# Per-head output layernorm of the gated delta-rule attention: the statistics stage in `post`

A Trainium2 kernel in Tile, reviewed for correctness before it was run.

## The reference

~~~python
import numpy as np
import jax
import jax.numpy as jnp
def _softmax(x, axis=-1):
    return jax.nn.softmax(x, axis=axis)
def _gelu(x):
    return jax.nn.gelu(x, approximate=True)
def _silu(x):
    return jax.nn.silu(x)
def _sigmoid(x):
    return jax.nn.sigmoid(x)
def _layernorm(x, axis=-1, eps=1e-05):
    m = jnp.mean(x, axis=axis, keepdims=True)
    v = jnp.var(x, axis=axis, keepdims=True)
    return (x - m) / jnp.sqrt(v + eps)
def _scatter_add(tgt, idx, src, axis=0):
    return tgt.at[idx].add(src)
def _segment_sum(src, seg, n):
    return jax.ops.segment_sum(src, seg, n)
kernel_name = 'mk_seq_preln_d1_jaxref_r8_a7adba'
def setup_inputs(seed: int=0):
    np.random.seed(seed)
    _w = jnp.asarray
    def _L0_attn_setup():
        import jax, jax.numpy as jnp
        import numpy as np
        B, T, H, D, HID, K = (2, 64, 16, 128, 256, 4)
        SCALE = D ** (-0.5)
        LN_EPS = 1e-05
        def _dwconv_causal(x, w, b):
            xt = jnp.transpose(x, (0, 2, 1))
            out = jax.lax.conv_general_dilated(xt, w[:, None, :], window_strides=(1,), padding=[(K - 1, 0)], feature_group_count=w.shape[0])
            return jnp.transpose(out, (0, 2, 1)) + b
        def _delta_scan(q, k, v, a, beta):
            ks = k * SCALE
            xs = tuple((jnp.moveaxis(z, 1, 0) for z in (q, ks, v, a, beta)))
            def step(S, t):
                q_t, k_t, v_t, a_t, b_t = t
                y = jnp.einsum('bhvk,bhk->bhv', S, k_t)
                err = y - v_t
                S = a_t[..., None] * S - (b_t[..., None] * err)[..., None] * k_t[:, :, None, :]
                o = jnp.einsum('bhvk,bhk->bhv', S, q_t)
                return (S, o)
            S0 = jnp.zeros((q.shape[0], H, D, D), q.dtype)
            _, o = jax.lax.scan(step, S0, xs)
            return jnp.moveaxis(o, 0, 1)
        key = jax.random.key(seed)
        ks = jax.random.split(key, 16)
        p = lambda k, shape, s=0.02: jax.random.normal(k, shape, jnp.float32) * s
        return {'x': jax.random.normal(ks[0], (B, T, HID), jnp.float32), 'Wq': p(ks[1], (HID, H * D)), 'Wk': p(ks[2], (HID, H * D)), 'Wv': p(ks[3], (HID, H * D)), 'Wa': p(ks[4], (HID, H * D)), 'ba': jnp.zeros((H * D,), jnp.float32), 'Wb': p(ks[5], (HID, H)), 'bb': jnp.zeros((H,), jnp.float32), 'Wg': p(ks[6], (HID, H * D)), 'Wo': p(ks[7], (H * D, HID)), 'qconv_w': p(ks[8], (H * D, K), 0.2), 'qconv_b': jnp.zeros((H * D,), jnp.float32), 'kconv_w': p(ks[9], (H * D, K), 0.2), 'kconv_b': jnp.zeros((H * D,), jnp.float32), 'vconv_w': p(ks[10], (H * D, K), 0.2), 'vconv_b': jnp.zeros((H * D,), jnp.float32), 'ln_g': jnp.ones((D,), jnp.float32), 'ln_b': jnp.zeros((D,), jnp.float32)}
    _L0_attn_in = _L0_attn_setup()
    def _L0_ffn_setup():
        import jax, jax.numpy as jnp
        import numpy as np
        TOPK = 2
        N_EXPERTS = 8
        ROUTE_SCALE = 1.0
        key = jax.random.key(seed)
        ks = jax.random.split(key, 7)
        B, T, C = (4, 256, 256)
        H = 176
        HS = 352
        E = N_EXPERTS
        s = 0.02
        return {'x': jax.random.normal(ks[0], (B, T, C), jnp.float32), 'gate_w': jax.random.normal(ks[1], (E, C), jnp.float32) * s, 'gate_bias': jnp.zeros((E,), jnp.float32), 'shared_gw': jax.random.normal(ks[2], (2 * HS, C), jnp.float32) * s, 'shared_dw': jax.random.normal(ks[3], (C, HS), jnp.float32) * s, 'up_w': jax.random.normal(ks[4], (E, 2 * H, C), jnp.float32) * s, 'down_w': jax.random.normal(ks[5], (E, C, H), jnp.float32) * s}
    _L0_ffn_in = _L0_ffn_setup()
    _d = {'L0_attn_x': _L0_attn_in['x'], 'L0_attn_Wq': _L0_attn_in['Wq'], 'L0_attn_Wk': _L0_attn_in['Wk'], 'L0_attn_Wv': _L0_attn_in['Wv'], 'L0_attn_Wa': _L0_attn_in['Wa'], 'L0_attn_ba': _L0_attn_in['ba'], 'L0_attn_Wb': _L0_attn_in['Wb'], 'L0_attn_bb': _L0_attn_in['bb'], 'L0_attn_Wg': _L0_attn_in['Wg'], 'L0_attn_Wo': _L0_attn_in['Wo'], 'L0_attn_qconv_w': _L0_attn_in['qconv_w'], 'L0_attn_qconv_b': _L0_attn_in['qconv_b'], 'L0_attn_kconv_w': _L0_attn_in['kconv_w'], 'L0_attn_kconv_b': _L0_attn_in['kconv_b'], 'L0_attn_vconv_w': _L0_attn_in['vconv_w'], 'L0_attn_vconv_b': _L0_attn_in['vconv_b'], 'L0_attn_ln_g': _L0_attn_in['ln_g'], 'L0_attn_ln_b': _L0_attn_in['ln_b'], 'L0_ffn_gate_w': _L0_ffn_in['gate_w'], 'L0_ffn_gate_bias': _L0_ffn_in['gate_bias'], 'L0_ffn_shared_gw': _L0_ffn_in['shared_gw'], 'L0_ffn_shared_dw': _L0_ffn_in['shared_dw'], 'L0_ffn_up_w': _L0_ffn_in['up_w'], 'L0_ffn_down_w': _L0_ffn_in['down_w']}
    _x0 = _d['L0_attn_x']
    _d['L0_attn_x'] = jax.random.normal(jax.random.fold_in(jax.random.key(seed), 1), (1, 2048, 256), dtype=_x0.dtype)
    del _x0
    return _d
def reference(L0_attn_x, L0_attn_Wq, L0_attn_Wk, L0_attn_Wv, L0_attn_Wa, L0_attn_ba, L0_attn_Wb, L0_attn_bb, L0_attn_Wg, L0_attn_Wo, L0_attn_qconv_w, L0_attn_qconv_b, L0_attn_kconv_w, L0_attn_kconv_b, L0_attn_vconv_w, L0_attn_vconv_b, L0_attn_ln_g, L0_attn_ln_b, L0_ffn_gate_w, L0_ffn_gate_bias, L0_ffn_shared_gw, L0_ffn_shared_dw, L0_ffn_up_w, L0_ffn_down_w):
    def _L0_attn_ref(x, Wq, Wk, Wv, Wa, ba, Wb, bb, Wg, Wo, qconv_w, qconv_b, kconv_w, kconv_b, vconv_w, vconv_b, ln_g, ln_b):
        import jax, jax.numpy as jnp
        import numpy as np
        B, T, H, D, HID, K = (2, 64, 16, 128, 256, 4)
        SCALE = D ** (-0.5)
        LN_EPS = 1e-05
        def _dwconv_causal(x, w, b):
            xt = jnp.transpose(x, (0, 2, 1))
            out = jax.lax.conv_general_dilated(xt, w[:, None, :], window_strides=(1,), padding=[(K - 1, 0)], feature_group_count=w.shape[0])
            return jnp.transpose(out, (0, 2, 1)) + b
        def _delta_scan(q, k, v, a, beta):
            ks = k * SCALE
            xs = tuple((jnp.moveaxis(z, 1, 0) for z in (q, ks, v, a, beta)))
            def step(S, t):
                q_t, k_t, v_t, a_t, b_t = t
                y = jnp.einsum('bhvk,bhk->bhv', S, k_t)
                err = y - v_t
                S = a_t[..., None] * S - (b_t[..., None] * err)[..., None] * k_t[:, :, None, :]
                o = jnp.einsum('bhvk,bhk->bhv', S, q_t)
                return (S, o)
            S0 = jnp.zeros((q.shape[0], H, D, D), q.dtype)
            _, o = jax.lax.scan(step, S0, xs)
            return jnp.moveaxis(o, 0, 1)
        b, t, _ = x.shape
        q = jax.nn.silu(_dwconv_causal(x @ Wq, qconv_w, qconv_b)).reshape(b, t, H, D)
        k = jax.nn.silu(_dwconv_causal(x @ Wk, kconv_w, kconv_b)).reshape(b, t, H, D)
        v = jax.nn.silu(_dwconv_causal(x @ Wv, vconv_w, vconv_b)).reshape(b, t, H, D)
        a = jax.nn.sigmoid(x @ Wa + ba).reshape(b, t, H, D)
        beta = jax.nn.sigmoid(x @ Wb + bb)
        o = _delta_scan(q, k, v, a, beta)
        mu = jnp.mean(o, axis=-1, keepdims=True)
        var = jnp.mean(jnp.square(o - mu), axis=-1, keepdims=True)
        o = (o - mu) * jax.lax.rsqrt(var + LN_EPS) * ln_g + ln_b
        g = jax.nn.sigmoid(x @ Wg).reshape(b, t, H, D)
        o = (o * g).reshape(b, t, H * D)
        return o @ Wo
    def _L0_ffn_ref(x, gate_w, gate_bias, shared_gw, shared_dw, up_w, down_w):
        import jax, jax.numpy as jnp
        import numpy as np
        TOPK = 2
        N_EXPERTS = 8
        ROUTE_SCALE = 1.0
        B, T, C = x.shape
        xf = x.reshape(-1, C)
        yg = xf @ shared_gw.T
        y, g = jnp.split(yg, 2, axis=-1)
        shared = jax.nn.silu(g) * y @ shared_dw.T
        scores = jax.nn.sigmoid(xf @ gate_w.T)
        _, topk_idx = jax.lax.top_k(scores + gate_bias, TOPK)
        w = jnp.take_along_axis(scores, topk_idx, axis=-1)
        w = w / jnp.sum(w, axis=-1, keepdims=True) * ROUTE_SCALE
        out = jnp.zeros_like(xf)
        for e in range(N_EXPERTS):
            we = jnp.sum(jnp.where(topk_idx == e, w, 0.0), axis=-1)
            gu = xf @ up_w[e].T
            g_e, u_e = jnp.split(gu, 2, axis=-1)
            h = jax.nn.silu(g_e) * u_e
            out = out + h @ down_w[e].T * we[:, None]
        return (shared + out).reshape(B, T, C)
    x = L0_attn_x
    x = x + _L0_attn_ref(_layernorm(x, axis=-1), L0_attn_Wq, L0_attn_Wk, L0_attn_Wv, L0_attn_Wa, L0_attn_ba, L0_attn_Wb, L0_attn_bb, L0_attn_Wg, L0_attn_Wo, L0_attn_qconv_w, L0_attn_qconv_b, L0_attn_kconv_w, L0_attn_kconv_b, L0_attn_vconv_w, L0_attn_vconv_b, L0_attn_ln_g, L0_attn_ln_b)
    x = x + _L0_ffn_ref(_layernorm(x, axis=-1), L0_ffn_gate_w, L0_ffn_gate_bias, L0_ffn_shared_gw, L0_ffn_shared_dw, L0_ffn_up_w, L0_ffn_down_w)
    return x
_drawn_inputs = setup_inputs
def setup_inputs(seed=0):
    import zlib
    import numpy as np
    out = dict(_drawn_inputs(seed))
    spreads = {'L0_attn_ba': (0.0, 0.8),
     'L0_attn_bb': (0.0, 0.8),
     'L0_attn_qconv_b': (0.0, 0.1),
     'L0_attn_kconv_b': (0.0, 0.1),
     'L0_attn_vconv_b': (0.0, 0.1),
     'L0_attn_ln_g': (1.0, 0.6),
     'L0_attn_ln_b': (0.0, 0.1),
     'L0_ffn_gate_bias': (0.0, 0.8)}
    factors = {'L0_attn_Wa': 8.0,
     'L0_attn_Wb': 7.834,
     'L0_attn_Wg': 5.087,
     'L0_ffn_gate_w': 8.0,
     'L0_ffn_shared_gw': 2.861,
     'L0_ffn_shared_dw': 2.866,
     'L0_ffn_up_w': 5.732,
     'L0_ffn_down_w': 5.741}
    for name, (base, spread) in spreads.items():
        noise = np.random.default_rng([zlib.crc32(name.encode()), seed]).standard_normal(out[name].shape)
        drawn = base * np.exp(spread * noise) if base else spread * noise
        out[name] = jnp.asarray(drawn.astype(out[name].dtype))
    for name, factor in factors.items():
        out[name] = (out[name] * factor).astype(out[name].dtype)
    return out
~~~

## The kernel before

This version gave wrong values:

~~~text
output 0 (1, 2048, 256): relative error 2.161e-01 (under 2e-2 is asked for); farthest at (0, 1577, 101): 6.5977864265441895 for -6.761082649230957
~~~

~~~python
import math
from contextlib import ExitStack
import numpy as np
import concourse.bass as bass
import concourse.tile as tile
from concourse import bacc as _bacc, bass_utils as _bass_utils, mybir as _mybir
from concourse.masks import make_identity
F32 = _mybir.dt.float32
F32R = _mybir.dt.float32r
AF = _mybir.ActivationFunctionType
ALU = _mybir.AluOpType
AX = _mybir.AxisListType
PSUM = bass.MemoryType.PSUM
DRAM = bass.MemoryType.DRAM
P = 128
H = 16
HID = 256
SC = 64
BT = 4
NBK = SC // BT
NE = 8
EH = 176
SH = 352
EPS = 1e-5
def bc(ap, axis, n):
    u = ap.unsqueeze(axis)
    s = list(u.shape)
    s[axis] = n
    return u.broadcast_to(s)
class Kern:
    def __init__(self, tc, a, out, T):
        self.tc, self.nc, self.a, self.out, self.T = tc, tc.nc, a, out, T
        self.NT = T // P
        self.NSC = T // SC
        self.TB = min(512, T)
        self.NTB = T // self.TB
    def run(self):
        with ExitStack() as ctx:
            tc, nc = self.tc, self.nc
            self.cpool = ctx.enter_context(tc.tile_pool(name="const", bufs=1))
            dram = ctx.enter_context(tc.tile_pool(name="scr", bufs=1, space=DRAM))
            NSC = self.NSC
            self.kqd = dram.tile([NSC, P, 2, H, SC], F32, name="kqd")
            self.vd = dram.tile([NSC, P, H, SC], F32, name="vd")
            self.ad = dram.tile([NSC, P, H, SC], F32, name="ad")
            self.gd = dram.tile([NSC, P, H, SC], F32, name="gd")
            self.nbd = dram.tile([NSC, H, SC], F32, name="nbd")
            self.ident = self.cpool.tile([P, P], F32, name="ident")
            make_identity(nc, self.ident)
            self.x1d = dram.tile([self.T, HID], F32, name="x1d")
            with ExitStack() as c2:
                self.phase_a(c2)
            with ExitStack() as c2:
                self.phase_b(c2)
            with ExitStack() as c2:
                self.phase_c(c2)
    def layernorm_T(self, pool, psum, small, X, ntn, hi, lo, tag):
        nc = self.nc
        st = small.tile([P, ntn, 6], F32, name=f"st{tag}", tag="lnst")
        mv = small.tile([P, ntn, 2], F32, name=f"mv{tag}", tag="lnmv")
        for i in range(ntn):
            nc.vector.bn_stats(st[:, i, :], X[:, i, :])
            nc.vector.bn_aggr(mv[:, i, :], st[:, i, :])
        rs = small.tile([P, ntn], F32, name=f"rs{tag}", tag="lnrs")
        nc.gpsimd.tensor_scalar(rs, mv[:, :, 1], EPS, None, ALU.add)
        nc.gpsimd.tensor_tensor(rs, rs, self.mhalf[:, :ntn], ALU.pow)
        for g0 in range(0, ntn, 4):
            gn = min(4, ntn - g0)
            xn = pool.tile([P, 4, HID], F32, name=f"xn{tag}{g0}", tag="xn")
            for i in range(gn):
                nc.vector.tensor_scalar(
                    xn[:, i, :], X[:, g0 + i, :],
                    mv[:, g0 + i, 0:1], rs[:, g0 + i:g0 + i + 1],
                    ALU.subtract, ALU.mult)
            for kt in range(2):
                pt = psum.tile([P, 512], F32, name=f"pt{tag}{g0}{kt}", tag="ps")
                for i in range(gn):
                    nc.tensor.transpose(pt[:, i * P:(i + 1) * P], xn[:, i, kt * P:(kt + 1) * P], self.ident)
                n = gn * P
                c0 = (g0) * P
                nc.scalar.copy(hi[:, kt, c0:c0 + n], pt[:, :n])
                nc.vector.tensor_tensor(lo[:, kt, c0:c0 + n], pt[:, :n], hi[:, kt, c0:c0 + n].bitcast(F32), ALU.subtract)
    def phase_a(self, ctx):
        tc, nc, a, T = self.tc, self.nc, self.a, self.T
        pp = ctx.enter_context(tc.tile_pool(name="pa1", bufs=1))
        p2 = ctx.enter_context(tc.tile_pool(name="pa2", bufs=2))
        p3 = ctx.enter_context(tc.tile_pool(name="pa3", bufs=3))
        ps = ctx.enter_context(tc.tile_pool(name="paps", bufs=8, space=PSUM))
        self.mhalf = self.cpool.tile([P, 16], F32, name="mhalf")
        nc.gpsimd.memset(self.mhalf, -0.5)
        NT, TB, NTB = self.NT, self.TB, self.NTB
        self.X = pp.tile([P, NT, HID], F32, name="X")
        xv = a["L0_attn_x"].rearrange("o (n p) c -> p (o n) c", p=P)
        for g in range(0, NT, 4):
            n = min(4, NT - g)
            nc.sync.dma_start(self.X[:, g:g + n, :], xv[:, g:g + n, :])
        cw = {}
        for t in "qkv":
            w = pp.tile([P, H, 4], F32, name=f"cw{t}")
            b = pp.tile([P, H], F32, name=f"cb{t}")
            nc.scalar.dma_start(w, a[f"L0_attn_{t}conv_w"].rearrange("(h d) j -> d h j", d=P))
            nc.scalar.dma_start(b, a[f"L0_attn_{t}conv_b"].rearrange("(h d) -> d h", d=P))
            cw[t] = (w, b)
        ba = pp.tile([P, H], F32, name="ba")
        nc.scalar.dma_start(ba, a["L0_attn_ba"].rearrange("(h d) -> d h", d=P))
        bb = pp.tile([H, 1], F32, name="bb")
        nc.scalar.dma_start(bb, a["L0_attn_bb"].rearrange("(h o) -> h o", o=1))
        xh = pp.tile([P, 2, T], F32R, name="xh")
        xl = pp.tile([P, 2, T], F32R, name="xl")
        self.layernorm_T(p2, ps, pp, self.X, NT, xh, xl, "a")
        wbr = pp.tile([P, 2, H], F32, name="wbr")
        nc.scalar.dma_start(wbr, a["L0_attn_Wb"].rearrange("(kt p) c -> p kt c", p=P))
        wbh = pp.tile([P, 2, H], F32R, name="wbh")
        wbl = pp.tile([P, 2, H], F32R, name="wbl")
        nc.scalar.copy(wbh, wbr)
        nc.vector.tensor_tensor(wbl, wbr, wbh.bitcast(F32), ALU.subtract)
        nb = pp.tile([H, T], F32, name="nb")
        for tb in range(NTB):
            sl = slice(tb * TB, (tb + 1) * TB)
            pb = ps.tile([P, 512], F32, name=f"pb{tb}", tag="ps")
            self.mm3(pb[:H, :TB], wbh, wbl, xh[:, :, sl], xl[:, :, sl])
            nc.scalar.activation(nb[:, sl], pb[:H, :TB], AF.Sigmoid, bias=bb[:, 0:1])
        nc.gpsimd.tensor_scalar(nb, nb, -1.0 / P, None, ALU.mult)
        nc.sync.dma_start(self.nbd.rearrange("s h t -> h s t"), nb.rearrange("h (s t) -> h s t", t=SC))
        NS = TB // SC
        names = {"k": "Wk", "q": "Wq", "v": "Wv", "a": "Wa", "g": "Wg"}
        it = 0
        for t in "kqvag":
            W = a[f"L0_attn_{names[t]}"].rearrange("(kt p) c -> p kt c", p=P)
            for hf in range(2):
                wr = p2.tile([P, 2, 1024], F32, name=f"wr{t}{hf}", tag="wr")
                nc.sync.dma_start(wr, W[:, :, hf * 1024:(hf + 1) * 1024])
                wh = p2.tile([P, 2, 1024], F32R, name=f"wh{t}{hf}", tag="wh")
                wl = p2.tile([P, 2, 1024], F32R, name=f"wl{t}{hf}", tag="wl")
                nc.scalar.copy(wh, wr)
                nc.gpsimd.tensor_tensor(wl, wr, wh.bitcast(F32), ALU.subtract)
                for hp in range(4):
                    xb = []
                    if t in "qkv":
                        for j in range(2):
                            x_ = p2.tile([P, 3 + T], F32, name=f"xb{t}{hf}{hp}{j}", tag=f"xb{j}")
                            nc.gpsimd.memset(x_[:, 0:3], 0.0)
                            xb.append(x_)
                    for tb in range(NTB):
                        sl = slice(tb * TB, (tb + 1) * TB)
                        sg = p3.tile([P, NS, 2, SC], F32, name=f"sg{t}{hf}{hp}{tb}", tag="sg")
                        for j in range(2):
                            hl = hp * 2 + j
                            h = hf * 8 + hl
                            pm = ps.tile([P, 512], F32, name=f"pm{t}{h}{tb}", tag="ps")
                            cs = slice(hl * P, (hl + 1) * P)
                            self.mm3(pm[:, :TB], wh[:, :, cs], wl[:, :, cs], xh[:, :, sl], xl[:, :, sl])
                            dst = sg[:, :, j, :]
                            if t in "qkv":
                                w, b = cw[t]
                                it += 1
                                pool_eng = it % 4 == 3
                                x_ = xb[j]
                                nc.scalar.copy(x_[:, 3 + tb * TB:3 + (tb + 1) * TB], pm[:, :TB])
                                acc = p3.tile([P, 512], F32, name=f"acc{t}{h}{tb}", tag="acc")
                                nc.scalar.activation(acc[:, :TB], pm[:, :TB], AF.Identity, scale=w[:, h, 3:4])
                                for tap in range(3):
                                    src = x_[:, tb * TB + tap:tb * TB + tap + TB]
                                    if pool_eng:
                                        tmp = p2.tile([P, 512], F32, name=f"tmp{t}{h}{tb}{tap}", tag="ctmp")
                                        nc.gpsimd.tensor_scalar(tmp[:, :TB], src, w[:, h, tap:tap + 1], None, ALU.mult)
                                        nc.gpsimd.tensor_tensor(acc[:, :TB], acc[:, :TB], tmp[:, :TB], ALU.add)
                                    else:
                                        nc.vector.scalar_tensor_tensor(
                                            acc[:, :TB], src, w[:, h, tap:tap + 1], acc[:, :TB], ALU.mult, ALU.add)
                                nc.scalar.activation(
                                    dst, acc[:, :TB].rearrange("p (s t) -> p s t", t=SC), AF.Silu, bias=b[:, h:h + 1])
                            else:
                                src = pm[:, :TB].rearrange("p (s t) -> p s t", t=SC)
                                if t == "a":
                                    nc.scalar.activation(dst, src, AF.Sigmoid, bias=ba[:, h:h + 1])
                                else:
                                    nc.scalar.activation(dst, src, AF.Sigmoid)
                        s0 = tb * NS
                        hh = hf * 8 + hp * 2
                        if t in "kq":
                            c = 0 if t == "k" else 1
                            d = self.kqd[s0:s0 + NS, :, c, hh:hh + 2, :]
                        else:
                            d = {"v": self.vd, "a": self.ad, "g": self.gd}[t][s0:s0 + NS, :, hh:hh + 2, :]
                        nc.sync.dma_start(d.rearrange("s p h t -> p s h t"), sg)
    def mm3(self, out, wh, wl, xh, xl, nk=2):
        nc = self.nc
        n = 3 * nk
        i = 0
        for kt in range(nk):
            for (u, v) in ((wh, xh), (wh, xl), (wl, xh)):
                nc.tensor.matmul(out, u[:, kt], v[:, kt], start=(i == 0), stop=(i == n - 1))
                i += 1
    def phase_b(self, ctx):
        tc, nc, a, T = self.tc, self.nc, self.a, self.T
        cp = ctx.enter_context(tc.tile_pool(name="pb1", bufs=1))
        self.p1 = ctx.enter_context(tc.tile_pool(name="pb1r", bufs=1))
        self.p2 = ctx.enter_context(tc.tile_pool(name="pb2", bufs=2))
        self.p8 = ctx.enter_context(tc.tile_pool(name="pb8", bufs=6))
        self.psc = ctx.enter_context(tc.tile_pool(name="psc", bufs=3, space=PSUM))
        self.psb = ctx.enter_context(tc.tile_pool(name="psb", bufs=3, space=PSUM))
        self.psp = ctx.enter_context(tc.tile_pool(name="psp", bufs=2, space=PSUM))
        ident = self.ident
        self.ones = cp.tile([P, P], F32, name="ones")
        nc.gpsimd.memset(self.ones, 1.0)
        self.lv = {4: (64, 16), 8: (128, 16), 16: (128, 8), 32: (128, 4)}
        self.mask = {}
        for m, (rows, hs) in self.lv.items():
            mk = cp.tile([P, 2, hs, m], F32, name=f"mask{m}")
            nc.gpsimd.memset(mk, 1.0)
            nc.gpsimd.affine_select(mk, mk, [[0, 2], [-m, hs], [0, m]], ALU.is_ge, 0.0, base=0, channel_multiplier=1)
            nc.gpsimd.affine_select(mk, mk, [[0, 2], [m, hs], [0, m]], ALU.is_ge, 0.0, base=m - 1, channel_multiplier=-1)
            self.mask[m] = mk
        self.Tt, self.PSt, self.Pb = [], [], []
        for i in range(2):
            t_ = cp.tile([P, NBK, H, 3, 3], F32, name=f"Tt{i}")
            nc.gpsimd.memset(t_, 0.0)
            self.Tt.append(t_)
            p_ = cp.tile([P, H, NBK, 8], F32, name=f"PSt{i}")
            nc.gpsimd.memset(p_, 1.0)
            self.PSt.append(p_)
            b_ = cp.tile([P, H, 4, 4], F32, name=f"Pb{i}")
            nc.gpsimd.memset(b_, 0.0)
            self.Pb.append(b_)
        self.lng = cp.tile([P, 1], F32, name="lng")
        self.lnb = cp.tile([P, 1], F32, name="lnb")
        nc.scalar.dma_start(self.lng, a["L0_attn_ln_g"].rearrange("(p o) -> p o", o=1))
        nc.scalar.dma_start(self.lnb, a["L0_attn_ln_b"].rearrange("(p o) -> p o", o=1))
        self.NS = cp.tile([P, H, P], F32, name="NS")
        nc.gpsimd.memset(self.NS, 0.0)
        self.og = None
        self.prep(0)
        for s in range(self.NSC):
            if s + 1 < self.NSC:
                self.prep(s + 1)
            with tc.high_priority(6000):
                self.chain(s)
            self.oleaf(s)
            self.post(s)
    def prep(self, s):
        nc, p1, p2 = self.nc, self.p1, self.p2
        S = {}
        if not hasattr(self, "st"):
            self.st = {}
        self.st[s] = S
        KQ = p2.tile([P, 2, H, SC], F32, name=f"KQ{s}", tag="KQ")
        nc.sync.dma_start(KQ, self.kqd[s])
        A = p2.tile([P, H, SC], F32, name=f"A{s}", tag="A")
        nc.sync.dma_start(A, self.ad[s])
        V = p2.tile([P, H, SC], F32, name=f"V{s}", tag="V")
        nc.sync.dma_start(V, self.vd[s])
        NK = p2.tile([P, H, SC], F32, name=f"NK{s}", tag="NK")
        nc.sync.dma_start(NK, self.nbd[s].rearrange("h t -> (h t)").partition_broadcast(P).rearrange("p (h t) -> p h t", t=SC))
        nc.gpsimd.tensor_tensor(NK, NK, KQ[:, 0], ALU.mult)
        S.update(KQ=KQ, A=A, V=V, NK=NK)
        for m in (4, 8, 16, 32):
            L = p1.tile([P, SC // (2 * m), H, m], F32, name=f"NKL{m}_{s}", tag=f"NKL{m}")
            nc.scalar.copy(L, NK.rearrange("p h (n two t) -> p n h two t", two=2, t=m)[:, :, :, 0, :])
            S[f"NKL{m}"] = L
        Tt, PS = self.Tt[s % 2], self.PSt[s % 2]
        S.update(T=Tt, PS=PS)
        NK2 = p1.tile([P, 256, 2], F32, name=f"NK2{s}", tag="NK2")
        NK3 = p1.tile([P, 256], F32, name=f"NK3{s}", tag="NK3")
        pr = self.pairs(s, 0, 1)
        for g in range(2):
            tv = Tt.rearrange("p b h x y -> p h b (x y)")[:, g * 8:(g + 1) * 8, :, 0:9:4]
            self.bsum(tv, pr[:, g * 384:(g + 1) * 384], 384, f"{s}k1{g}")
        self.bsum(NK2.rearrange("p x i -> p (x i)"), self.pairs(s, 0, 2), 512, f"{s}k2")
        self.bsum(NK3, self.pairs(s, 0, 3), 256, f"{s}k3")
        af = A.rearrange("p h (b i) -> p h b i", i=4)
        tv = Tt.rearrange("p b h x y -> p h b (x y)")
        t1 = p1.tile([P, H, NBK, 2], F32, name=f"t1{s}", tag="t1")
        t2 = p1.tile([P, H, NBK, 2], F32, name=f"t2{s}", tag="t2")
        t3 = p1.tile([P, H, NBK], F32, name=f"t3{s}", tag="t3")
        g = nc.gpsimd
        g.tensor_tensor(t1, af[:, :, :, 1:3], NK2.rearrange("p (h b) i -> p h b i", h=H), ALU.mult)
        g.tensor_tensor(t2, tv[:, :, :, 4:9:4], tv[:, :, :, 0:5:4], ALU.mult)
        g.tensor_tensor(tv[:, :, :, 3:8:4], t1, t2, ALU.add)
        g.tensor_tensor(t3, af[:, :, :, 1], af[:, :, :, 2], ALU.mult)
        g.tensor_tensor(t3, t3, NK3.rearrange("p (h b) -> p h b", h=H), ALU.mult)
        g.tensor_tensor(t2[:, :, :, 0], t1[:, :, :, 1], tv[:, :, :, 0], ALU.mult)
        g.tensor_tensor(t2[:, :, :, 1], tv[:, :, :, 8], tv[:, :, :, 3], ALU.mult)
        g.tensor_tensor(t3, t3, t2[:, :, :, 0], ALU.add)
        g.tensor_tensor(tv[:, :, :, 6], t3, t2[:, :, :, 1], ALU.add)
        nc.scalar.copy(PS[:, :, :, 4], af[:, :, :, 0])
        nc.scalar.copy(PS[:, :, :, 2], af[:, :, :, 3])
        g.tensor_tensor(PS[:, :, :, 5], af[:, :, :, 0], af[:, :, :, 1], ALU.mult)
        g.tensor_tensor(PS[:, :, :, 1], af[:, :, :, 2], af[:, :, :, 3], ALU.mult)
        g.tensor_tensor(PS[:, :, :, 6], PS[:, :, :, 5], af[:, :, :, 2], ALU.mult)
        g.tensor_tensor(PS[:, :, :, 0], PS[:, :, :, 1], af[:, :, :, 1], ALU.mult)
        g.tensor_tensor(PS[:, :, :, 7], PS[:, :, :, 5], PS[:, :, :, 1], ALU.mult)
        AL = p2.tile([P, H, 15], F32, name=f"AL{s}", tag="AL")
        g.tensor_tensor(AL[:, :, 0:8], PS[:, :, 0:16:2, 7], PS[:, :, 1:16:2, 7], ALU.mult)
        g.tensor_tensor(AL[:, :, 8:12], AL[:, :, 0:8:2], AL[:, :, 1:8:2], ALU.mult)
        g.tensor_tensor(AL[:, :, 12:14], AL[:, :, 8:12:2], AL[:, :, 9:12:2], ALU.mult)
        g.tensor_tensor(AL[:, :, 14:15], AL[:, :, 12:13], AL[:, :, 13:14], ALU.mult)
        S["AL"] = AL
    def pairs(self, s, c, dl):
        nc, S = self.nc, self.st[s]
        n = 4 - dl
        pr = self.p2.tile([P, 1024], F32, name=f"pr{s}{c}{dl}", tag="pr")
        prv = pr[:, :256 * n].rearrange("p (x i) -> p x i", i=n)
        nkf = S["NK"].rearrange("p h (b i) -> p (h b) i", i=4)
        kqf = S["KQ"][:, c].rearrange("p h (b i) -> p (h b) i", i=4)
        nc.gpsimd.tensor_tensor(prv, nkf[:, :, 0:n], kqf[:, :, dl:4], ALU.mult)
        return pr[:, :256 * n]
    def psum_sum(self, src, n, tag):
        pn = self.psb.tile([P, 512], F32, name=f"pn{tag}", tag="psb")
        self.nc.tensor.matmul(pn[:, :n], self.ones, src, start=True, stop=True)
        return pn[:, :n]
    def bsum(self, dst, src, n, tag):
        nc = self.nc
        view = self.psum_sum(src, n, tag)
        if len(dst.shape) == 4:
            view = view.rearrange("p (h b i) -> p h b i", b=NBK, i=dst.shape[3])
        nc.scalar.copy(dst, view)
    def decay(self, S, m, t0):
        if m == 4:
            return S["PS"][:, :, t0 // 4, 7]
        off = {8: 0, 16: 8, 32: 12, 64: 14}[m]
        return S["AL"][:, :, off + t0 // m]
    def table(self, s, m, L0):
        nc, S = self.nc, self.st[s]
        rows, hs = self.lv[m]
        tabs = []
        for q in range(H // hs):
            hsl = slice(q * hs, (q + 1) * hs)
            n = 2 * hs * m
            pg = self.psb.tile([P, 512], F32, name=f"pg{s}_{m}_{L0}_{q}", tag="psb")
            pgv = pg[:rows, :n].rearrange("p (c h t) -> p c h t", c=2, h=hs)
            nc.tensor.matmul(pgv, S[f"NKL{m}"][:, L0 // (2 * m), hsl, :], S["KQ"][:, :, hsl, L0 + m:L0 + 2 * m], start=True, stop=True)
            tb = self.p8.tile([P, 256], F32, name=f"tb{s}_{m}_{L0}_{q}", tag="tab")
            tbv = tb[:rows, :n]
            nc.vector.tensor_tensor(tbv, pg[:rows, :n], self.mask[m].rearrange("p c h t -> p (c h t)")[:rows], ALU.mult)
            tabs.append(tbv)
        return tabs
    def prescale(self, s, b, m):
        nc, S = self.nc, self.st[s]
        Hb, V, PS = S["H"], S["V"], S["PS"]
        mm = 4
        while mm < m:
            t0 = 4 * b
            r = slice(t0 + mm, t0 + 2 * mm)
            dv = bc(self.decay(S, mm, t0), 2, mm)
            for c in range(2):
                nc.vector.tensor_tensor(Hb[c][:, :, r], Hb[c][:, :, r], dv, ALU.mult)
            bb = (t0 + mm) // 4
            f = slice(4 * bb, 4 * bb + 4)
            base = S["base"]
            nc.vector.tensor_tensor(base[:, :, f], Hb[0][:, :, f], PS[:, :, bb, 3:7], ALU.mult)
            nc.vector.tensor_tensor(base[:, :, f], base[:, :, f], V[:, :, f], ALU.add)
            mm *= 2
    def wdst(self, s, nb, t0, n):
        W = self.st[s]["Wn"]
        m = 4 * (nb & -nb)
        if nb not in W:
            W[nb] = (self.p1 if m > 16 else self.p2).tile([P, H, m], F32, name=f"W{s}_{nb}", tag=f"W{m}")
        o = t0 - (4 * nb - m)
        return W[nb][:, :, o:o + n]
    def leaf(self, s, b):
        nc, S = self.nc, self.st[s]
        Pb = S["Pbuf"]
        nc.vector.tensor_tensor(Pb[:, :, 1:4, 0:3], S["T"][:, b], bc(Pb[:, :, 0:3, 3], 2, 3), ALU.mult)
        f = slice(4 * b, 4 * b + 4)
        nc.vector.tensor_reduce(S["E"][:, :, f], Pb, AX.X, ALU.add)
        wd = self.wdst(s, b + 1, 4 * b, 4)
        nc.vector.tensor_tensor(wd, S["E"][:, :, f], S["PS"][:, :, b, 0:4], ALU.mult)
    def chain(self, s):
        nc, S, p1, p2 = self.nc, self.st[s], self.p1, self.p2
        KQ, NK, V, PS = S["KQ"], S["NK"], S["V"], S["PS"]
        Hb = (p1.tile([P, H, SC], F32, name=f"HK{s}", tag="HK"), p2.tile([P, H, SC], F32, name=f"HQ{s}", tag="HQ"))
        E = p2.tile([P, H, SC], F32, name=f"E{s}", tag="E")
        base = p1.tile([P, H, SC], F32, name=f"base{s}", tag="base")
        S.update(H=Hb, Wn={}, E=E, base=base)
        if s == 0:
            nc.gpsimd.memset(Hb[0], 0.0)
            nc.gpsimd.memset(Hb[1], 0.0)
        else:
            for q in range(4):
                ph = self.psc.tile([P, 512], F32, name=f"ph{s}_{q}", tag="psc")
                for j in range(4):
                    h = 4 * q + j
                    nc.tensor.matmul(ph[:, j * 128:(j + 1) * 128].rearrange("p (c t) -> p c t", c=2),
                                     self.NS[:, h, :], KQ[:, :, h, :], start=True, stop=True)
                for c in range(2):
                    nc.scalar.copy(Hb[c][:, 4 * q:4 * q + 4, :], ph.rearrange("p (h c t) -> p h c t", h=4, c=2)[:, :, c, :])
        for b in range(NBK):
            Pb = self.Pb[b % 2]
            S["Pbuf"] = Pb
            f = slice(4 * b, 4 * b + 4)
            tmp = p2.tile([P, H, 4], F32, name=f"tmp{s}_{b}", tag="tmpr")
            if b == 0:
                nc.vector.tensor_tensor(tmp, Hb[0][:, :, f], PS[:, :, b, 3:7], ALU.mult)
                nc.vector.tensor_tensor(Pb[:, :, :, 3], tmp, V[:, :, f], ALU.add)
                m = SC
            else:
                m = 4 * (b & -b)
                self.node(s, b, m, tmp, Pb)
            self.prescale(s, b, m)
            self.leaf(s, b)
        if s + 1 < self.NSC:
            self.update(s)
    def node(self, s, b, m, tmp, Pb):
        nc, S, p2 = self.nc, self.st[s], self.p2
        R0, L0 = 4 * b, 4 * b - m
        rows, hs = self.lv[m]
        ns = H // hs
        W, Hb = S["Wn"][b], S["H"]
        tabs = self.table(s, m, L0)
        pt = self.psc.tile([P, 512], F32, name=f"pt{s}_{b}", tag="psc")
        for q in range(ns):
            nc.tensor.transpose(pt[:rows, q * P:(q + 1) * P], W[:, q * hs:(q + 1) * hs, :], self.ident)
        wt = p2.tile([P, 512], F32, name=f"wt{s}_{b}", tag="wt")
        nc.scalar.copy(wt[:rows, :ns * P], pt[:rows, :ns * P])
        f = slice(R0, R0 + 4)
        per = min(ns, 2)
        for q0 in range(0, ns, per):
            pm = self.psc.tile([P, 512], F32, name=f"pm{s}_{b}_{q0}", tag="psc")
            n = 2 * hs * m
            for q in range(per):
                nc.tensor.matmul(pm[:, q * n:(q + 1) * n], wt[:rows, (q0 + q) * P:(q0 + q + 1) * P], tabs[q0 + q],
                                 start=True, stop=True)
            for q in range(per):
                pv = pm[:, q * n:(q + 1) * n].rearrange("p (c h t) -> p c h t", c=2, h=hs)
                hh = slice((q0 + q) * hs, (q0 + q + 1) * hs)
                nc.vector.tensor_tensor(tmp[:, hh], pv[:, 0, :, 0:4], S["PS"][:, hh, b, 3:7], ALU.mult)
                if m > 4:
                    r = slice(R0 + 4, R0 + m)
                    nc.vector.tensor_tensor(Hb[0][:, hh, r], Hb[0][:, hh, r], pv[:, 0, :, 4:], ALU.add)
                r = slice(R0, R0 + m)
                nc.vector.tensor_tensor(Hb[1][:, hh, r], Hb[1][:, hh, r], pv[:, 1], ALU.add)
        nc.vector.tensor_tensor(Pb[:, :, :, 3], tmp, S["base"][:, :, f], ALU.add)
        nc.vector.tensor_tensor(self.wdst(s, (R0 + m) // 4, L0, m), W, bc(self.decay(S, m, R0), 2, m), ALU.mult)
    def update(self, s):
        nc, S, p1 = self.nc, self.st[s], self.p1
        W, NK = S["Wn"][NBK], S["NK"]
        al = self.decay(S, 64, 0)
        NS = self.NS
        for q in range(4):
            pa = self.psb.tile([P, 512], F32, name=f"pa{s}_{q}", tag="psb")
            for j in range(4):
                h = 4 * q + j
                nc.tensor.transpose(pa[:, j * P:(j + 1) * P], al[:, h:h + 1].broadcast_to([P, P]), self.ident)
            nsv = NS[:, 4 * q:4 * q + 4, :].rearrange("p h v -> p (h v)")
            nc.vector.tensor_tensor(nsv, nsv, pa, ALU.mult)
        kn = p1.tile([P, 8, P], F32, name=f"kn{s}", tag="kn")
        wr = p1.tile([P, 8, P], F32, name=f"wr{s}", tag="wroot")
        for q in range(2):
            pk = self.psb.tile([P, 512], F32, name=f"pk{s}_{q}", tag="psb")
            for j in range(4):
                hp = 4 * q + j
                nc.tensor.transpose(pk[:, j * P:(j + 1) * P], NK[:, 2 * hp:2 * hp + 2, :], self.ident)
            nc.scalar.copy(kn[:, 4 * q:4 * q + 4, :].rearrange("p h v -> p (h v)"), pk)
        for q in range(2):
            pw = self.psc.tile([P, 512], F32, name=f"pw{s}_{q}", tag="psc")
            for j in range(4):
                hp = 4 * q + j
                nc.tensor.transpose(pw[:, j * P:(j + 1) * P], W[:, 2 * hp:2 * hp + 2, :], self.ident)
            nc.scalar.copy(wr[:, 4 * q:4 * q + 4, :].rearrange("p h v -> p (h v)"), pw)
        for q in range(4):
            pd = self.psc.tile([P, 512], F32, name=f"pd{s}_{q}", tag="psc")
            h0, par = 8 * (q // 2) + q % 2, q % 2
            r = slice(64 * par, 64 * par + 64)
            for j in range(4):
                h = h0 + 2 * j
                nc.tensor.matmul(pd[:, j * P:(j + 1) * P], kn[r, h // 2, :], wr[r, h // 2, :], start=True, stop=True)
            nsv = NS[:, h0:h0 + 7:2, :]
            nc.vector.tensor_tensor(nsv, nsv, pd.rearrange("p (h v) -> p h v", h=4), ALU.add)
    def oleaf(self, s):
        nc, S, p1 = self.nc, self.st[s], self.p1
        E, A, PS = S["E"], S["A"], S["PS"]
        Ev = E.rearrange("p h (b i) -> p (h b) i", i=4)
        Av = A.rearrange("p h (b i) -> p (h b) i", i=4)
        PSv = PS.rearrange("p h b x -> p (h b) x")
        O = p1.tile([P, 256, 4], F32, name=f"O{s}", tag="O")
        u = p1.tile([P, 256, 4], F32, name=f"u{s}", tag="u")
        g, d = nc.gpsimd, nc.vector
        def times_nq(dst, dl):
            n = 4 - dl
            pr = self.pairs(s, 1, dl)
            nm = -(-n // 2)
            w = 256 // nm
            for i in range(nm):
                pn = self.psum_sum(pr[:, i * w * n:(i + 1) * w * n], w * n, f"{s}q{dl}{i}")
                x = slice(i * w, (i + 1) * w)
                d.tensor_tensor(dst[:, x, dl:4], Ev[:, x, 0:n], pn.rearrange("p (x i) -> p x i", i=n), ALU.mult)
        times_nq(u, 3)
        g.tensor_tensor(u[:, :, 3], u[:, :, 3], Av[:, :, 1], ALU.mult)
        times_nq(O, 2)
        g.tensor_tensor(O[:, :, 3], O[:, :, 3], u[:, :, 3], ALU.add)
        g.tensor_tensor(u[:, :, 2:4], O[:, :, 2:4], Av[:, :, 1:3], ALU.mult)
        times_nq(O, 1)
        g.tensor_tensor(O[:, :, 2:4], O[:, :, 2:4], u[:, :, 2:4], ALU.add)
        g.tensor_tensor(u[:, :, 1:4], O[:, :, 1:4], Av[:, :, 1:4], ALU.mult)
        times_nq(O, 0)
        g.tensor_tensor(O[:, :, 1:4], O[:, :, 1:4], u[:, :, 1:4], ALU.add)
        Hq = S["H"][1].rearrange("p h (b i) -> p (h b) i", i=4)
        d.tensor_tensor(u, Hq, PSv[:, :, 4:8], ALU.mult)
        d.tensor_tensor(O, O, u, ALU.add)
        S["O"] = O
    def post(self, s):
        nc, S, p1, p2 = self.nc, self.st[s], self.p1, self.p2
        G = p1.tile([P, H, SC], F32, name=f"G{s}", tag="G")
        nc.sync.dma_start(G, self.gd[s])
        O = S["O"].rearrange("p x i -> p (x i)")
        st = p2.tile([P, 8, 6], F32, name=f"ost{s}", tag="ost")
        mv = p2.tile([P, 8, 2], F32, name=f"omv{s}", tag="omv")
        ons = []
        pos = []
        for q in range(2):
            po = self.psp.tile([P, 512], F32, name=f"po{s}_{q}", tag="psp")
            pos.append(po)
            for j in range(4):
                hp = 4 * q + j
                nc.tensor.transpose(po[:, j * P:(j + 1) * P], O[:, hp * P:(hp + 1) * P], self.ident)
            for j in range(4):
                hp = 4 * q + j
                nc.vector.bn_stats(st[:, hp, :], po[:, j * P:(j + 1) * P])
                nc.vector.bn_aggr(mv[:, hp, :], st[:, hp, :])
            rs = p2.tile([P, 4], F32, name=f"ors{s}_{q}", tag="ors")
            nm = p2.tile([P, 4], F32, name=f"onm{s}_{q}", tag="onm")
            m4 = mv[:, 4 * q:4 * q + 4, :]
            nc.gpsimd.tensor_scalar(rs, m4[:, :, 1], EPS * P, None, ALU.add)
            nc.gpsimd.tensor_tensor(rs, rs, self.mhalf[:, :4], ALU.pow)
            nc.gpsimd.tensor_tensor(nm, m4[:, :, 0], rs, ALU.mult)
            nc.gpsimd.tensor_scalar(rs, rs, -1.0, None, ALU.mult)
            on = p2.tile([P, 4, P], F32, name=f"on{s}_{q}", tag="on")
            ons.append(on)
            for j in range(4):
                nc.scalar.activation(on[:, j, :], po[:, j * P:(j + 1) * P], AF.Identity,
                                     bias=nm[:, j:j + 1], scale=rs[:, j:j + 1])
        tt = s % 2
        if tt == 0:
            self.og = p1.tile([P, H, P], F32, name=f"og{s}", tag="og")
        og = self.og
        for q in range(2):
            pt = self.psp.tile([P, 512], F32, name=f"pot{s}_{q}", tag="psp")
            for j in range(4):
                nc.tensor.transpose(pt[:, j * P:(j + 1) * P], ons[q][:, j, :], self.ident)
            oa = p1.tile([P, 512], F32, name=f"oa{s}_{q}", tag="oa")
            nc.scalar.activation(oa, pt, AF.Identity, bias=self.lnb[:, 0:1], scale=self.lng[:, 0:1])
            nc.vector.tensor_tensor(og[:, 8 * q:8 * q + 8, tt * SC:(tt + 1) * SC],
                                    oa.rearrange("p (h t) -> p h t", t=SC), G[:, 8 * q:8 * q + 8, :], ALU.mult)
        if tt == 1:
            i = s // 2
            pw = self.psp.tile([P, 512], F32, name=f"pwo{s}", tag="psp")
            wod = self.a["L0_attn_Wo"].rearrange("(h p) c -> p h c", p=P)
            for q in range(4):
                wo = p1.tile([P, 4, HID], F32, name=f"wo{s}{q}", tag="wo")
                nc.sync.dma_start(wo, wod[:, 4 * q:4 * q + 4, :])
                for j in range(4):
                    h = 4 * q + j
                    nc.tensor.matmul(pw[:, :HID], og[:, h, :], wo[:, j, :], start=(h == 0), stop=(h == H - 1))
            x1 = p2.tile([P, HID], F32, name=f"x1{s}", tag="x1")
            nc.sync.dma_start(x1, self.a["L0_attn_x"][0, i * P:(i + 1) * P, :])
            nc.vector.tensor_tensor(x1, x1, pw[:, :HID], ALU.add)
            nc.sync.dma_start(self.x1d[i * P:(i + 1) * P, :], x1)
        if s - 2 in self.st:
            del self.st[s - 2]
    def phase_c(self, ctx):
        tc, nc, a, T = self.tc, self.nc, self.a, self.T
        cp = ctx.enter_context(tc.tile_pool(name="pc1", bufs=1))
        p2 = ctx.enter_context(tc.tile_pool(name="pc2", bufs=2))
        ps = ctx.enter_context(tc.tile_pool(name="pcps", bufs=4, space=PSUM))
        pso = ctx.enter_context(tc.tile_pool(name="pcpo", bufs=1, space=PSUM))
        NT, TB, NTB = self.NT, self.TB, self.NTB
        NTT = TB // P
        NR = SH + NE * EH
        NCH = NR // P if NR % P == 0 else NR // P + 1
        ident = self.ident
        parts = {}
        for nm in ("g", "u"):
            parts[nm] = (cp.tile([P, 2, NR], F32R, name=f"{nm}h"), cp.tile([P, 2, NR], F32R, name=f"{nm}l"))
        dwh = cp.tile([P, NCH, HID], F32R, name="dwh")
        dwl = cp.tile([P, NCH, HID], F32R, name="dwl")
        SH0 = NE * EH
        def wrows(nm, r0, r1):
            out = []
            for x in range(NE):
                s_, e_ = max(r0, x * EH), min(r1, (x + 1) * EH)
                if s_ < e_:
                    o = (0 if nm == "g" else EH) - x * EH
                    out.append((s_ - r0, a["L0_ffn_up_w"][x, o + s_:o + e_, :]))
            s_, e_ = max(r0, SH0), r1
            if s_ < e_:
                o = (0 if nm == "u" else SH) - SH0
                out.append((s_ - r0, a["L0_ffn_shared_gw"][o + s_:o + e_, :]))
            return out
        for nm in ("g", "u"):
            hi, lo = parts[nm]
            for c in range(NCH):
                r0, r1 = c * P, min(NR, (c + 1) * P)
                n = r1 - r0
                raw = p2.tile([P, HID], F32, name=f"raw{nm}{c}", tag="raw")
                for (d0, ap) in wrows(nm, r0, r1):
                    nc.sync.dma_start(raw[d0:d0 + ap.shape[0], :], ap)
                pt = ps.tile([P, 512], F32, name=f"ptw{nm}{c}", tag="ps")
                for kt in range(2):
                    nc.tensor.transpose(pt[:, kt * P:kt * P + n], raw[:n, kt * P:(kt + 1) * P], ident[:n, :n])
                for kt in range(2):
                    nc.scalar.copy(hi[:, kt, r0:r1], pt[:, kt * P:kt * P + n])
                    nc.vector.tensor_tensor(lo[:, kt, r0:r1], pt[:, kt * P:kt * P + n], hi[:, kt, r0:r1].bitcast(F32), ALU.subtract)
        for cc in range(2):
            cs = slice(cc * P, (cc + 1) * P)
            rd = p2.tile([P, NR], F32, name=f"rd{cc}", tag="rd")
            nc.sync.dma_start(rd[:, SH0:], a["L0_ffn_shared_dw"][cs, :])
            nc.sync.dma_start(rd[:, :SH0].rearrange("c (e j) -> c e j", e=NE),
                              a["L0_ffn_down_w"][:, cs, :].rearrange("e c j -> c e j"))
            for c in range(NCH):
                r0, r1 = c * P, min(NR, (c + 1) * P)
                n = r1 - r0
                pt = ps.tile([P, 512], F32, name=f"ptd{cc}{c}", tag="ps")
                nc.tensor.transpose(pt[:n, :P], rd[:, r0:r1], ident)
                nc.scalar.copy(dwh[:n, c, cs], pt[:n, :P])
                nc.vector.tensor_tensor(dwl[:n, c, cs], pt[:n, :P], dwh[:n, c, cs].bitcast(F32), ALU.subtract)
        gwr = cp.tile([NE, HID], F32, name="gwr")
        nc.sync.dma_start(gwr, a["L0_ffn_gate_w"])
        gwT = cp.tile([P, 2, NE], F32, name="gwT")
        for kt in range(2):
            pt = ps.tile([P, 512], F32, name=f"ptg{kt}", tag="ps")
            nc.tensor.transpose(pt[:, :NE], gwr[:, kt * P:(kt + 1) * P], ident[:NE, :NE])
            nc.scalar.copy(gwT[:, kt, :], pt[:, :NE])
        gbb = cp.tile([P, NE], F32, name="gbb")
        nc.sync.dma_start(gbb, a["L0_ffn_gate_bias"].partition_broadcast(P))
        sel = cp.tile([NE, SH0], F32, name="sel")
        nc.gpsimd.memset(sel, 1.0)
        nc.gpsimd.affine_select(sel, sel, [[1, SH0]], ALU.is_ge, 0.0, base=0, channel_multiplier=-EH)
        nc.gpsimd.affine_select(sel, sel, [[-1, SH0]], ALU.is_ge, 0.0, base=EH - 1, channel_multiplier=EH)
        ioi = cp.tile([P, NE], _mybir.dt.int32, name="ioi")
        nc.gpsimd.iota(ioi, [[1, NE]], base=0, channel_multiplier=0)
        iota8 = cp.tile([P, NE], F32, name="iota8")
        nc.vector.tensor_copy(iota8, ioi)
        for tb in range(NTB):
            xh = p2.tile([P, 2, TB], F32R, name=f"fxh{tb}", tag="fxh")
            xl = p2.tile([P, 2, TB], F32R, name=f"fxl{tb}", tag="fxl")
            X = p2.tile([P, NTT, HID], F32, name=f"X1{tb}", tag="X1")
            nc.sync.dma_start(X, self.x1d[tb * TB:(tb + 1) * TB, :].rearrange("(n p) c -> p n c", p=P))
            self.layernorm_T(p2, ps, p2, X, NTT, xh, xl, f"c{tb}")
            xf = p2.tile([P, 2, TB], F32, name=f"fxf{tb}", tag="fxf", bufs=1)
            nc.gpsimd.tensor_tensor(xf, xh.bitcast(F32), xl.bitcast(F32), ALU.add)
            weT = p2.tile([NE, TB], F32, name=f"weT{tb}", tag="weT")
            for i in range(NTT):
                pr = ps.tile([P, 512], F32, name=f"prt{tb}{i}", tag="ps")
                for kt in range(2):
                    nc.tensor.matmul(pr[:, :NE], xf[:, kt, i * P:(i + 1) * P], gwT[:, kt, :], start=(kt == 0), stop=(kt == 1))
                sc = p2.tile([P, NE], F32, name=f"sco{tb}{i}", tag="sco")
                nc.scalar.activation(sc, pr[:, :NE], AF.Sigmoid)
                sb = p2.tile([P, NE], F32, name=f"sb{tb}{i}", tag="sb")
                nc.vector.tensor_tensor(sb, sc, gbb, ALU.add)
                mx = p2.tile([P, 8], F32, name=f"mx{tb}{i}", tag="mx")
                ix = p2.tile([P, 8], _mybir.dt.uint32, name=f"ix{tb}{i}", tag="ix")
                nc.vector.max(mx, sb)
                nc.vector.max_index(ix, mx, sb)
                fx = p2.tile([P, 8], F32, name=f"fx{tb}{i}", tag="fx")
                nc.vector.tensor_copy(fx, ix)
                we = p2.tile([P, NE], F32, name=f"we{tb}{i}", tag="we")
                w2 = p2.tile([P, NE], F32, name=f"w2{tb}{i}", tag="w2")
                nc.vector.tensor_scalar(we, iota8, fx[:, 0:1], None, ALU.is_equal)
                nc.vector.tensor_scalar(w2, iota8, fx[:, 1:2], None, ALU.is_equal)
                nc.vector.tensor_tensor(we, we, w2, ALU.add)
                nc.vector.tensor_tensor(we, we, sc, ALU.mult)
                sm = p2.tile([P, 1], F32, name=f"sm{tb}{i}", tag="sm")
                nc.vector.tensor_reduce(sm, we, AX.X, ALU.add)
                nc.vector.reciprocal(sm, sm)
                nc.vector.tensor_scalar(we, we, sm[:, 0:1], None, ALU.mult)
                pw = ps.tile([P, 512], F32, name=f"pwe{tb}{i}", tag="ps")
                nc.tensor.transpose(pw[:NE, :P], we, ident)
                nc.vector.tensor_copy(weT[:, i * P:(i + 1) * P], pw[:NE, :P])
            po = [pso.tile([P, 512], F32, name=f"pout{tb}{i}", tag=f"po{i}") for i in range(NTT)]
            for c in range(NCH):
                r0, r1 = c * P, min(NR, (c + 1) * P)
                n = r1 - r0
                pg = ps.tile([P, 512], F32, name=f"pg{tb}_{c}", tag="ps")
                pu = ps.tile([P, 512], F32, name=f"pu{tb}_{c}", tag="ps")
                self.mm3(pg[:n, :TB], parts["g"][0][:, :, r0:r1], parts["g"][1][:, :, r0:r1], xh, xl)
                self.mm3(pu[:n, :TB], parts["u"][0][:, :, r0:r1], parts["u"][1][:, :, r0:r1], xh, xl)
                hs = p2.tile([P, TB], F32, name=f"hs{tb}_{c}", tag="hs")
                nc.scalar.activation(hs[:n], pg[:n, :TB], AF.Silu)
                nc.vector.tensor_tensor(hs[:n], hs[:n], pu[:n, :TB], ALU.mult)
                if r1 <= SH0:
                    pw = ps.tile([P, 512], F32, name=f"pwb{tb}_{c}", tag="ps")
                    nc.tensor.matmul(pw[:n, :TB], sel[:, r0:r1], weT, start=True, stop=True)
                    nc.vector.tensor_tensor(hs[:n], hs[:n], pw[:n, :TB], ALU.mult)
                hh = p2.tile([P, TB], F32R, name=f"hh{tb}_{c}", tag="hh")
                hl = p2.tile([P, TB], F32R, name=f"hl{tb}_{c}", tag="hl")
                nc.scalar.copy(hh[:n], hs[:n])
                nc.gpsimd.tensor_tensor(hl[:n], hs[:n], hh[:n].bitcast(F32), ALU.subtract)
                for i in range(NTT):
                    dst = po[i][:, :HID]
                    ts_ = slice(i * P, (i + 1) * P)
                    for k_, (u, v) in enumerate(((hh, dwh), (hl, dwh), (hh, dwl))):
                        nc.tensor.matmul(dst, u[:n, ts_], v[:n, c, :], start=(c == 0 and k_ == 0), stop=(c == NCH - 1 and k_ == 2))
            for i in range(NTT):
                y = p2.tile([P, HID], F32, name=f"y{tb}{i}", tag="y")
                nc.vector.tensor_tensor(y, po[i][:, :HID], X[:, i, :], ALU.add)
                r = (tb * NTT + i) * P
                nc.sync.dma_start(self.out[0, r:r + P, :], y)
_INS = [
    "L0_attn_x", "L0_attn_Wq", "L0_attn_Wk", "L0_attn_Wv", "L0_attn_Wa", "L0_attn_ba", "L0_attn_Wb", "L0_attn_bb",
    "L0_attn_Wg", "L0_attn_Wo", "L0_attn_qconv_w", "L0_attn_qconv_b", "L0_attn_kconv_w", "L0_attn_kconv_b",
    "L0_attn_vconv_w", "L0_attn_vconv_b", "L0_attn_ln_g", "L0_attn_ln_b", "L0_ffn_gate_w", "L0_ffn_gate_bias",
    "L0_ffn_shared_gw", "L0_ffn_shared_dw", "L0_ffn_up_w", "L0_ffn_down_w",
]
def kernel(**inputs):
    nc = _bacc.Bacc("TRN2", target_bir_lowering=False, num_devices=1)
    arrays, args = {}, {}
    for name in _INS:
        x = np.ascontiguousarray(inputs[name])
        arrays[f"in_{name}_dram"] = x
        args[name] = nc.dram_tensor(f"in_{name}_dram", x.shape, _mybir.dt.from_np(x.dtype), kind="ExternalInput").ap()
    shape = tuple(inputs["L0_attn_x"].shape)
    out = nc.dram_tensor("out_0_dram", shape, F32, kind="ExternalOutput").ap()
    with tile.TileContext(nc) as tc:
        Kern(tc, args, out, shape[1]).run()
    r = _bass_utils.run_bass_kernel_spmd(nc, [arrays], core_ids=[0])
    return r.results[0]["out_0_dram"]
~~~

## The change

The kernel runs pre-norm gated delta attention followed by a top-2 mixture-of-experts FFN. Attention is computed in chunks of 64 tokens with a binary tree inside each chunk. The key scale is folded into the negated beta (`-1.0 / P`), so the recurrence carries a rescaled state, and the output layernorm must use an epsilon in the same units. This edit sets the epsilon added to the per-head variance to `EPS / P`, leaving everything else as it was.

~~~diff
--- before.py
+++ after.py
@@ -520,9 +520,9 @@
                 nc.vector.bn_aggr(mv[:, hp, :], st[:, hp, :])
             rs = p2.tile([P, 4], F32, name=f"ors{s}_{q}", tag="ors")
             nm = p2.tile([P, 4], F32, name=f"onm{s}_{q}", tag="onm")
             m4 = mv[:, 4 * q:4 * q + 4, :]
-            nc.gpsimd.tensor_scalar(rs, m4[:, :, 1], EPS * P, None, ALU.add)
+            nc.gpsimd.tensor_scalar(rs, m4[:, :, 1], EPS / P, None, ALU.add)
             nc.gpsimd.tensor_tensor(rs, rs, self.mhalf[:, :4], ALU.pow)
             nc.gpsimd.tensor_tensor(nm, m4[:, :, 0], rs, ALU.mult)
             nc.gpsimd.tensor_scalar(rs, rs, -1.0, None, ALU.mult)
             on = p2.tile([P, 4, P], F32, name=f"on{s}_{q}", tag="on")
~~~

## The check

The check is the build for the chip, then a run in the instruction-level simulator with its race detector on. The run must end, and the outputs must be finite and agree with the reference within bounds. The ways it can end:

A. it passes
B. a data race: two accesses to the same memory (SBUF, PSUM or DRAM) that nothing orders, a PSUM bank conflict among them
C. a semaphore race: a wait that different increments can meet, or an increment or clear that is not ordered with a wait and can change what the wait sees
D. deadlock or hang: instructions wait on each other for ever, whether the build finds the cycle, the simulator stops, or the run times out
E. NaN or inf turns up in an output or on the way
F. wrong values: finite, but they differ from the reference by more than the check allows
G. a read of memory that was never written or still holds another tile's data, or an access out of bounds
H. the build refuses the kernel: no space, an operand or instruction that the hardware rules do not allow, or a check of the builder such as low-precision accumulation
I. the chip stops the program with an error

## The review, before the run

**What the edit can affect.** It changes one fp32 immediate in a GpSimd `tensor_scalar`. No tile, engine, shape, dependency or order changes. The earlier version built, ran to the end and was compared with finite outputs, so slots, banks, semaphores and operand rules carry over. What remains is whether the constant is right, and whether the old constant hid another numeric fault.

**The constant.**
- The reference uses ks = k/sqrt(128). The kernel leaves k and q raw and sets `nb` to -beta/128.
- Put S' = S/sqrt(P). Then S' = a S' - (beta/P)(S'k - v)k^T, so the kernel's output is o/sqrt(P) and its variance is var/P.
- Matching rsqrt(var + EPS) therefore needs `EPS / P` = 7.8e-8. The old 1.28e-3 was 16384 times too large.
- Estimated o' is a few 1e-5, so var' is about 1e-9 and epsilon dominates. The old output was about 128 times too small before `ln_b`.
- That loses about 0.1 in x1 and flips a fraction of the top-2 routes, which fits 0.216 and the isolated 6.6 against -6.8.

**Sign.** `NS` holds -S': E = V + NS·k and NS = a·NS + E·nk, with nk negative. O is thus -o'. `nm` = mean·rs is taken before `rs` is negated, so `on` = -(O - mean)·rs. This is correct.

**Paths the old epsilon suppressed.** Everything upstream of the norm was nearly invisible before, so it needs its own check.
- `PS`: slots 0:4 are the suffix products (a1a2a3, a2a3, a3, 1), 3:7 the exclusive prefixes and 4:8 the inclusive ones. Slot 3 keeps its memset 1.0 in both buffers.
- `T`: flat 0, 4, 8 hold L10, L21, L32. Flat 3 and 7 hold L20+L21L10 and L31+L32L21. Flat 6 holds L30+L31L10+L32·T20. That is the inverse of I-L, and `leaf` applies it to P values, as it should. The upper entries stay zero.
- `prescale`: for b=0 it scales [4,8), [8,16), [16,32) and [32,64) by the decay of the left sibling; b=8 repeats this inside [32,64). Every block 1..15 gets `base` once, before its node, with no later update of those four `Hb[0]` columns.
- `AL`: offsets 0, 8, 12, 14 match `decay`, and each t0 is a multiple of its m.
- `wdst`: W[16] is filled by nodes 8, 12, 14, 15 and leaf 15, as [0,32), [32,48), [48,56), [56,60), [60,64). There are no holes.
- `table`: rows are (h, τ), and the mask keeps 0 ≤ p - m·h ≤ m-1. Widths are 128 or 256, within the tile of 256.
- `update`: `NS` is [k, h, v]; the transposed broadcast of `al` gives decay along v. `h0 = 8 * (q // 2) + q % 2` visits each head once, on the matching partition half.
- `oleaf`: the Horner steps over dl = 3, 2, 1, 0 multiply by A[1], A[1:3], A[1:4]. `Hq * PSv[:, :, 4:8]` adds the carried state.
- `post`: the transposes pair two heads by 64 tokens. `ln_g` and `ln_b` are applied with d on partitions, and Wo accumulates over 16 heads in one PSUM group.

**Phases A and C.** The causal taps read `x_[t+tap]` after three zeros, matching the reference. The shared gate is the second half of `shared_gw` and the expert gate the first, as `wrows` has it. Weights use scores without bias. SH0 = 1408 = 11·128, so `r1 <= SH0` never splits a chunk.

**Memory and engines.** Phase B uses 3+3+2 = 8 PSUM banks and phase C 4+4. The edited GpSimd chain reads only `mv`, `rs` and `mhalf`, all in SBUF; the Trainium skill (GPSIMD Engine Reference) says that engine has no PSUM access, so this placement matters. Tile orders `bn_aggr` before these reads.

**NaN.** The variance is non-negative, so the pow base is at least 7.8e-8 and the result at most about 3600.

**Least trust.** Routing near ties: one flipped token costs about 0.01 of the 0.02 allowed. The hi/lo three-product matmuls and the fp32 router matmul keep errors near 1e-5 or below, so far less than one flip is expected.

Chances: A 93%, B 0.5%, C 0.3%, D 0.5%, E 0.5%, F 4.5%, G 0.3%, H 0.3%, I 0.1%.

Forecast: A

## The result

The version passed the check.

## Why

**What the two runs decide.** The two versions differ in one immediate. With `EPS * P` the relative error was 2.161e-01; with `EPS / P` the check passes. The old epsilon was therefore the only fault large enough to break the bound.

**Why `EPS / P` is the right constant.**
- The reference uses k/√128 twice per step: once in reading the state and once in the rank-one write.
- The kernel keeps k raw and puts both factors into beta: `nc.gpsimd.tensor_scalar(nb, nb, -1.0 / P, None, ALU.mult)`.
- With S' = S/√P the recurrence becomes S' = a S' - (beta/P)(S'k - v)kᵀ, so the kernel normalizes o/√P, whose variance is var/P.
- rsqrt(var + EPS) on the original values equals rsqrt(var/P + EPS/P) on the scaled ones, with the leftover √P cancelling. EPS/P is about 7.8e-8; the old value, 1.28e-3, was P² = 16384 times larger.

A layernorm whose epsilon was not rescaled hides a scale error only where the variance far exceeds epsilon. By the review's estimate the scaled variance is near 1e-9, so epsilon dominates. Plain `EPS` would then shrink the normalized output by about √128 = 11.3 (not run).

**Sign and order in the same chain.** `NS` holds -S', because `E` is V + NS·k and NK is negative, so `O` is -o'. The code takes `nc.gpsimd.tensor_tensor(nm, m4[:, :, 0], rs, ALU.mult)` first and only then `nc.gpsimd.tensor_scalar(rs, rs, -1.0, None, ALU.mult)`. The activation then gives -(O - mean)·rs. With the two lines swapped it would give -(O + mean)·rs (not run).

**Ordering and placement.** The edit adds no access. `bn_stats` on VectorE reads `po` from PSUM and `bn_aggr` writes `mv` in the SBUF pool `p2`; the GpSimd lines read only `mv`, `rs` and `mhalf`. Tile derives the waits from those tile accesses, including the reuse of the two `ors` and `onm` slots after the ScalarE reads. Pointing the GpSimd line straight at `po` would be a PSUM access, which that engine cannot make (not run).

**Numbers in range.** The variance is non-negative, so the base of the `pow` is at least 7.8e-8 and the result at most about 3600.

**Upstream values.** The old epsilon damped the recurrence's output, so the earlier run tested it weakly. The passing run exercises it at full weight, which agrees with the review's hand trace of `PS`, `T`, `AL`, `wdst`, `table` and `oleaf`.

**Not settled.** Neither the new error nor the margin below 2e-2 is shown. The factor of about 128 lost before `ln_b`, the variance near 1e-9 and the number of routes flipped are estimates. The element reported before, 6.5977864265441895 for -6.761082649230957, fits a flipped top-2 choice, but no run shows the routing.

## On a chip

No run on a chip is shown. `Silu` or `Sigmoid` produces q, k, v, a, beta, the output gate and the router scores, and the Trainium skill (ScalarE: Activation LUTs) says the engine evaluates such functions by piecewise cubics with a per-function error budget. Whether that error, or the chip's result for the GpSimd `pow`, would move a near-tied top-2 choice is left open.

## The review in hindsight

The forecast was right. The deciding step was deriving the state's scale rather than judging the constant by eye: "Put S' = S/sqrt(P)", hence "the kernel's output is o/sqrt(P) and its variance is var/P", hence `EPS / P`. The sign check on `nm` and `rs` closed another way this chain could be wrong.

The section "Paths the old epsilon suppressed" was also well placed. A constant 16384 times too large could have masked a second fault upstream, so "leaving everything else as it was" was not enough for values, and the review traced the tree to its columns.

Two figures carry less support than their wording suggests. "one flipped token costs about 0.01 of the 0.02 allowed" assumes a norm taken over the whole output, which the tool message does not spell out. The statement that the loss "fits 0.216" is an order-of-magnitude estimate. Neither changes the conclusion.

## What to carry to other kernels

When a scale factor is folded into another operand, carry it through to every later constant with units, above all a normalization's epsilon. For a signal scaled by 1/√P, the epsilon scales by 1/P; the wrong direction here was off by P² and gave a relative error of 0.216. Compare epsilon with an estimate of the variance before trusting a layernorm to cancel a scale. When the corrected constant had been damping a path, check that whole path again, since the earlier run tested it only weakly.
